# A change to a kernel

A Trainium2 kernel in Tile. Each change is traced through the code before it is run; then its result is given, and at the end why.

## The inputs

From the reference program:

~~~python
kernel_name = 'mk_macaron_d2_jaxref_r8_38b5b1'
~~~

The reference program's inputs, by name, type and shape:

~~~text
L0_attn_x: float32 [8, 256, 128]
L0_attn_w_q: float32 [128, 128]
L0_attn_w_k: float32 [128, 128]
L0_attn_w_v: float32 [128, 128]
L0_attn_w_o: float32 [128, 128]
L0_ffn_W_in: float32 [128, 128]
L0_ffn_in_norm_w: float32 [128]
L0_ffn_Wr: float32 [8, 128]
L0_ffn_expert_bias: float32 [8]
L0_ffn_Wg: float32 [8, 512, 128]
L0_ffn_Wu: float32 [8, 512, 128]
L0_ffn_Wd: float32 [8, 128, 512]
L0_ffn_enorm_w: float32 [8, 128]
L0_ffn_out_norm_w: float32 [128]
L0_ffn_W_out: float32 [128, 128]
L1_attn_W_uv: float32 [128, 256]
L1_attn_W_o: float32 [128, 128]
L1_attn_rpe_in_w: float32 [1, 32]
L1_attn_rpe_hid_w: float32 [3, 32, 32]
L1_attn_rpe_ln_g: float32 [3, 32]
L1_attn_rpe_ln_b: float32 [3, 32]
L1_attn_rpe_out_w: float32 [32, 128]
L1_attn_decay_gamma: float32 [128]
L1_ffn_W_r: float32 [128, 128]
L1_ffn_W_k: float32 [128, 128]
L1_ffn_W_v: float32 [128, 128]
L1_ffn_mu_r: float32 [128]
L1_ffn_mu_k: float32 [128]
~~~

## The kernel

This version passes the check below. Parts that the changes do not touch are left out, as marked.

~~~python
from contextlib import ExitStack
from functools import partial
import concourse.bass as bass
import concourse.tile as tile
from concourse import mybir
from concourse.bass import ts
from concourse.masks import make_identity
from concourse._compat import with_exitstack
F32 = mybir.dt.float32
AF = mybir.ActivationFunctionType
ALU = mybir.AluOpType
AX = mybir.AxisListType
PSUM = bass.MemoryType.PSUM
P = 128
B, S, D = 8, 256, 128
NCH = 4
TPC = 4
CT = TPC * P
H, HD = 16, 8
E, DFF = 8, 512
NFC = DFF // P
FEAT, LAYERS = 32, 3
RMS_EPS = 1.1920928955078125e-07
LN_EPS = 1e-05
GAMMA_LOW = 0.99
BIG = 1e30
I32 = mybir.dt.int32
NTOK = B * S
ROW = D + 1
# ... lines 30 to 37 stand in the diff
def macaron_kernel(ctx: ExitStack, tc: tile.TileContext, a: dict, out: bass.AP):
    nc = tc.nc
    const = ctx.enter_context(tc.tile_pool(name="const", bufs=1))
    resid = ctx.enter_context(tc.tile_pool(name="resid", bufs=1))
    norm = ctx.enter_context(tc.tile_pool(name="norm", bufs=2))
    small = ctx.enter_context(tc.tile_pool(name="small", bufs=4))
    xntp = ctx.enter_context(tc.tile_pool(name="xntp", bufs=4))
    psum = ctx.enter_context(tc.tile_pool(name="psum", bufs=1, space=PSUM))
    turn = {"bank": 0, "pair": 0}
    def bank(name, tag=None):
        if tag is None:
            tag = ("sa", "sb", "px", "py", "pz")[turn["bank"] % 5]
            turn["bank"] += 1
        if tag[0] == "p":
            return bank_pair(name, tag)[:, 0, :]
        return psum.tile([P, 512], F32, tag=tag, name=name)
# ... lines 54 to 57 left out
        return psum.tile([P, 2, 512], F32, tag=tag, name=name)
    ident = const.tile([P, P], F32, tag="ident", name="ident")
    make_identity(nc, ident)
    ln_eps = const.tile([P, 1], F32, tag="ln_eps", name="ln_eps")
    nc.gpsimd.memset(ln_eps, LN_EPS)
    mhalf = const.tile([P, 1], F32, tag="mhalf", name="mhalf")
    nc.gpsimd.memset(mhalf, -0.5)
    rms_eps = const.tile([P, 1], F32, tag="rms_eps", name="rms_eps")
    nc.gpsimd.memset(rms_eps, RMS_EPS)
    x_src = a["x"].rearrange("b (i p) c -> p (b i) c", p=P)
    out_dst = out.rearrange("b (i p) c -> p (b i) c", p=P)
    xs = [resid.tile([P, TPC, D], F32, tag=f"x{c}", name=f"x{c}") for c in range(NCH)]
    def load_x(c):
        nc.sync.dma_start(xs[c], x_src[:, ts(c, TPC), :])
    def pack(name, widths, rows=P):
        t = const.tile([rows, sum(widths)], F32, tag=name, name=name)
        nc.sync.dma_start(t, a[name])
        cuts, o = [], 0
        for w in widths:
            cuts.append(t[:, o : o + w])
# ... lines 78 to 101 stand in the diff
    )
    rpe_g = rpe_g.rearrange("p (l f) -> p l f", l=LAYERS)
    rpe_b = rpe_b.rearrange("p (l f) -> p l f", l=LAYERS)
    rpe_hid, rpe_out = pack("pack4", [LAYERS * FEAT, D], rows=FEAT)
    rpe_hid = rpe_hid.rearrange("p (l f) -> p l f", l=LAYERS)
    wq_t, wk_t, wv_t, wo_t, decay, dft, idft, rw_r, rw_k, rw_v, mu_r, mu_k, w_uv, w_go = pack(
        "pack5", [D, D, D, D, D, 2 * 512, 4 * S, D, D, D, 1, 1, 2 * D, D]
    )
    dft = dft.rearrange("p (i f) -> p i f", i=2)
    idft = idft.rearrange("p (q m) -> p q m", q=4)
    om_r = const.tile([P, 1], F32, tag="om_r", name="om_r")
    om_k = const.tile([P, 1], F32, tag="om_k", name="om_k")
    def fold_mu():
        for dst, src in ((om_r, mu_r), (om_k, mu_k)):
            nc.vector.tensor_scalar(dst, src, -1.0, 1.0, ALU.mult, ALU.add)
    def transpose_tiles(src, name):
        pt = bank(name)
        for t in range(TPC):
            nc.tensor.transpose(pt[:, ts(t, P)], src[:, t, :], ident)
        return pt
    def bc_last(ap, n):
        return ap.unsqueeze(len(ap.shape)).to_broadcast([*ap.shape, n])
    def layernorm_t(c, name):
        x = xs[c]
        mean = small.tile([P, TPC], F32, tag="mean", name=f"mean_{name}")
        nc.vector.tensor_reduce(mean, x, AX.X, ALU.add)
        nc.vector.tensor_scalar(mean, mean, 1.0 / D, None, ALU.mult)
        xn = norm.tile([P, TPC, D], F32, tag="xn", name=f"xn_{name}")
        nc.vector.tensor_sub(xn, x, bc_last(mean, D))
        rs = small.tile([P, TPC], F32, tag="lnrs", name=f"lnrs_{name}")
        inv_rms(xn, rs, f"ln_{name}", ln_eps)
        nc.vector.tensor_mul(xn, xn, bc_last(rs, D))
        pt = transpose_tiles(xn, f"pxn_{name}")
        xt = xntp.tile([P, CT], F32, tag="xnt", name=f"xnt_{name}")
        nc.scalar.copy(xt, pt)
        return xt
    def inv_rms(src, dst, name, eps=rms_eps):
        n = src.shape[1]
        sq = norm.tile([P, n, D], F32, tag="sq", name=f"sq_{name}")
        nc.scalar.activation(sq, src, AF.Square)
        nc.vector.tensor_reduce(dst, sq, AX.X, ALU.add)
        nc.scalar.activation(dst, dst, AF.Sqrt, bias=eps, scale=1.0 / D)
        nc.vector.reciprocal(dst, dst)
    def project(xt, w, name):
        pp = bank(name).rearrange("p (t d) -> p t d", t=TPC)
        for t in range(TPC):
            nc.tensor.matmul(pp[:, t, :], xt[:, ts(t, P)], w, start=True, stop=True)
        return pp
    def add_to_x(c, pp, factor):
        nc.vector.scalar_tensor_tensor(xs[c], pp, factor, xs[c], ALU.mult, ALU.add)
    tf = const.tile([P, 4, D], F32, tag="tf", name="tf")
    filt = const.tile([P, 2, D], F32, tag="filt", name="filt")
    rpe = ctx.enter_context(tc.tile_pool(name="rpe", bufs=2))
    def filter_pieces():
        st = {}
        def first():
            st["h"] = rpe.tile([P, 2, FEAT], F32, tag="h", name="rpe_h0")
            for i in range(2):
                nc.scalar.activation(st["h"][:, i, :], rpe_in, AF.Silu, scale=idx_col[:, i : i + 1])
        def normed(l):
            h = st["h"]
            bs = rpe.tile([P, 2, 6], F32, tag="st", name=f"rpe_st{l}")
# ... lines 164 to 172 left out
        def scaled(l):
# ... lines 174 to 179 left out
            row = [P, 2, FEAT]
# ... lines 181 to 183 left out
        def turned(name):
            src = st["hn"]
            pt = bank(f"prpe_{name}", "sa")[0:FEAT, 0:S]
            for i in range(2):
                nc.tensor.transpose(pt[:, ts(i, P)], src[:, i, :], ident)
            st["ht"] = rpe.tile([FEAT, S], F32, tag="ht", name=f"rpe_ht_{name}")
            nc.vector.tensor_copy(st["ht"], pt)
        def hidden(l):
            ph = bank(f"prh{l}", "sa")[:, 0 : 2 * FEAT].rearrange("p (i f) -> p i f", i=2)
            for i in range(2):
                nc.tensor.matmul(ph[:, i, :], st["ht"][:, ts(i, P)], rpe_hid[:, l, :], start=True, stop=True)
            st["h"] = rpe.tile([P, 2, FEAT], F32, tag="h", name=f"rpe_h{l + 1}")
            nc.scalar.activation(st["h"], ph, AF.Silu)
            st["hn"] = st["h"]
        def last():
            pp = bank("prt", "sa")[:, 0 : 2 * D].rearrange("p (i d) -> p i d", i=2)
            for i in range(2):
                nc.tensor.matmul(pp[:, i, :], st["ht"][:, ts(i, P)], rpe_out, start=True, stop=True)
            nc.vector.tensor_copy(filt, pp)
        pieces = [first]
        for l in range(LAYERS):
            pieces += [
                partial(normed, l),
                partial(scaled, l),
                partial(turned, f"n{l}"),
                partial(hidden, l),
            ]
        return pieces + [partial(turned, "out"), last]
    def decay_pieces():
        st = {}
        def base_():
            st["lg"] = rpe.tile([P, D], F32, tag="lg", name="lg")
            nc.scalar.activation(st["lg"], decay, AF.Tanh, scale=0.5)
            half = 0.5 * (1.0 - GAMMA_LOW)
            nc.vector.tensor_scalar(st["lg"], st["lg"], half, GAMMA_LOW + half, ALU.mult, ALU.add)
        def power():
            nc.scalar.activation(st["lg"], st["lg"], AF.Ln)
            dec = rpe.tile([P, 2, D], F32, tag="dec", name="dec")
            for i in range(2):
                nc.scalar.activation(dec[:, i, :], st["lg"], AF.Exp, scale=idx_col[:, i : i + 1])
            nc.vector.tensor_mul(filt, filt, dec)
        def transform():
            pf = bank("ptf", "sa").rearrange("p (q d) -> p q d", q=4)
            for q in range(4):
                for i in range(2):
                    nc.tensor.matmul(
                        pf[:, q, :], dft[:, i, ts(q, P)], filt[:, i, :], start=(i == 0), stop=(i == 1)
# ... lines 231 to 233 left out
    win_r = const.tile([P, D + E], F32, tag="win_r", name="win_r")
    wmean = const.tile([P, 1], F32, tag="wmean", name="wmean")
    nc.vector.tensor_reduce(wmean, win, AX.X, ALU.add)
    nc.vector.tensor_scalar(wmean, wmean, 1.0 / D, None, ALU.mult)
    nc.vector.tensor_scalar(win, win, wmean, None, ALU.subtract)
    wrn = const.tile([P, E], F32, tag="wrn", name="wrn")
    nc.vector.tensor_scalar(wrn, wr_t, inw, None, ALU.mult)
    pwr = bank("pwr", "sa")[:, 0 : D + E]
    nc.tensor.transpose(pwr[:, 0:D], win, ident)
    nc.tensor.matmul(pwr[:, D : D + E], win, wrn, start=True, stop=True)
    nc.scalar.copy(win_r, pwr)
    wout_o = const.tile([P, D], F32, tag="wout_o", name="wout_o")
    def fold_out():
        nc.vector.tensor_scalar(wout_o, wout_t, onw, 0.5, ALU.mult, ALU.mult)
    thr = tabc[:, 0 : E * E].rearrange("p (e j) -> p e j", e=E)
    upto = tabc[:, E * E : 2 * E * E].rearrange("p (e f) -> p e f", e=E)
    o = 2 * E * E
# ... lines 251 to 257 stand in the diff
    def dispatch(f, c, mp):
        n = f"f{f}_{c}"
        st = {}
        def turned():
            x = xs[c]
            pt = bank(f"pxt_{n}", "sa")
            for t in range(TPC):
                nc.tensor.transpose(pt[:, ts(t, P)], x[:, t, :], ident)
            st["xt"] = xntp.tile([P, CT], F32, tag="xnt", name=f"xnt_{n}")
            nc.scalar.copy(st["xt"], pt)
            st["u"] = mp.tile([P, TPC, D + E], F32, tag="u", name=f"u_{n}")
            st["ss"] = small.tile([P, TPC], F32, tag="ss", name=f"ss_{n}")
        def measured():
            x = xs[c]
            bs = small.tile([P, TPC, 6], F32, tag="ast", name=f"ast_{n}")
            mv = small.tile([P, TPC, 2], F32, tag="amv", name=f"amv_{n}")
# ... lines 274 to 277 left out
            st["z"] = small.tile([P, TPC], F32, tag="z", name=f"z_{n}")
            nc.vector.tensor_scalar(st["z"], mv[:, :, 1], RMS_EPS, RMS_EPS * LN_EPS, ALU.mult, ALU.add)
        def product(i):
            pp = bank(f"pin_{n}_{i}", "sa" if f else None)[:, 0 : 2 * (D + E)]
            pp = pp.rearrange("p (j d) -> p j d", j=2)
            for j in range(2):
                nc.tensor.matmul(
                    pp[:, j, :], st["xt"][:, ts(2 * i + j, P)], win_r, start=True, stop=True
                )
            u = st["u"][:, 2 * i : 2 * i + 2]
            nc.scalar.copy(u, pp)
            sq = norm.tile([P, 2, D], F32, tag="sq", name=f"sqin_{n}_{i}")
            for j in range(2):
                t = 2 * i + j
                nc.scalar.activation(
                    sq[:, j], u[:, j, 0:D], AF.Square, accum_out=st["ss"][:, t : t + 1]
                )
        def normed():
            ri = small.tile([P, TPC], F32, tag="ri", name=f"ri_{n}")
            nc.vector.scalar_tensor_tensor(ri, st["ss"], 1.0 / D, st["z"], ALU.mult, ALU.add)
# ... lines 298 to 311 stand in the diff
                st["lb"] = small.tile(sh, F32, tag="lb", name=f"lb_{n}")
                nc.vector.tensor_add(st["lb"], st["lg"], eb.unsqueeze(1).to_broadcast(sh))
                st["one"] = small.tile([P, TPC, 2, E], F32, tag="one", name=f"one_{n}")
            lb, one = st["lb"], st["one"]
            mx = small.tile([P, TPC], F32, tag=f"mx{k}", name=f"mx{k}_{n}")
            nc.vector.tensor_reduce(mx, lb, AX.X, ALU.max)
            eq = small.tile(sh, F32, tag=f"eq{k}", name=f"eq{k}_{n}")
            nc.vector.tensor_tensor(eq, lb, bc_last(mx, E), ALU.is_equal)
            nc.vector.tensor_mul(eq, eq, order.unsqueeze(1).to_broadcast(sh))
            nc.vector.tensor_reduce(mx, eq, AX.X, ALU.max)
            nc.vector.tensor_tensor(one[:, :, k, :], eq, bc_last(mx, E), ALU.is_equal)
            if k == 0:
                nc.vector.scalar_tensor_tensor(lb, one[:, :, 0, :], -BIG, lb, ALU.mult, ALU.add)
# ... lines 325 to 333 stand in the diff
                nc.tensor.matmul(
                    pr[:, t + 1 :, :],
                    ones,
                    mask[:, t : t + 1, :].to_broadcast([P, TPC - 1 - t, E]),
                    start=False,
# ... lines 339 to 381 stand in the diff
        cum = t_([P, E], "cum")
        nc.vector.tensor_reduce(cum, over, AX.X, ALU.add)
        sh = [P, NT, E]
        le = t_(sh, "le")
# ... lines 386 to 416 stand in the diff
        nc.vector.tensor_reduce(mx, lsel, AX.X, ALU.max)
        nc.vector.tensor_sub(g, lsel, bc_last(mx, 2))
        nc.scalar.activation(g, g, AF.Exp)
        nc.vector.tensor_reduce(mx, g, AX.X, ALU.add)
# ... lines 421 to 444 stand in the diff
            n = f"f{f}_{t}"
            pg = bank_pair(f"pg_{n}").rearrange("p i (k t) -> p (i k) t", k=2)
            for k in range(NFC):
                nc.tensor.matmul(pg[:, k, :], w[t][:, ts(k, P)], ht[t], start=True, stop=True)
            sg = mp.tile([P, NFC, TT], F32, tag="sg", name=f"sg_{n}", bufs=1)
            nc.scalar.activation(sg, pg, AF.Silu)
            return sg
        def up(t, sg):
            n = f"f{f}_{t}"
            pu = bank_pair(f"pu_{n}").rearrange("p i (k t) -> p (i k) t", k=2)
# ... lines 455 to 458 left out
            hg[t] = mp.tile([P, NFC, TT], F32, tag="hg", name=f"hg_{n}", bufs=2)
            nc.vector.tensor_mul(hg[t], pu, sg)
        def down(t):
            n = f"f{f}_{t}"
            py = bank(f"py_{n}", "sb")[:, 0 : 2 * D].rearrange("p (s d) -> p s d", s=2)
            for s in range(2):
                for k in range(NFC):
                    nc.tensor.matmul(
                        py[:, s, :],
                        hg[t][:, k, ts(s, P)],
                        w[t][:, 2 * DFF + k * D : 2 * DFF + k * D + D],
                        start=(k == 0),
                        stop=(k == NFC - 1),
                    )
            yrow = mp.tile([P, 2, ROW], F32, tag="yrow", name=f"yrow_{n}", bufs=2)
            sq = mp.tile([P, 2, D], F32, tag="ysq", name=f"ysq_{n}", bufs=2)
            for s in range(2):
                nc.scalar.activation(sq[:, s], py[:, s], AF.Square, accum_out=yrow[:, s, D : D + 1])
# ... lines 477 to 489 stand in the diff
                    oob_is_err=False,
                )
                tc.declare_no_dep(ins.ins, group=f"y2{f}", reason="rows of their own")
                tc.add_to_no_dep_group(f"y2{f}", ins.ins)
        for t in range(3):
            fetch_weights(t)
        for t in range(3):
            fetch_rows(t)
        turn_rows(0)
        for t in range(NT):
            sg = gate(t)
            if t + 1 < NT:
                turn_rows(t + 1)
            up(t, sg)
            if t < len(pieces):
                pieces[t]()
            if t > 0:
                down(t - 1)
            if t + 3 < NT:
                fetch_rows(t + 3)
                fetch_weights(t + 3)
        down(NT - 1)
    def combine(f, c, gates, y2, mp):
        n = f"f{f}_{c}"
        st = {}
        def fetch():
            st["y"] = mp.tile([P, 2, TPC, ROW], F32, tag="y", name=f"y_{n}", bufs=2)
            for k in range(2):
                r = k * NTOK + c * CT
                nc.sync.dma_start(st["y"][:, k], y2[r : r + CT, :].rearrange("(t p) c -> p t c", p=P))
        def sums():
            y = st["y"]
            st["cf"] = small.tile([P, 2, TPC], F32, tag="cf", name=f"cf_{n}")
            nc.vector.tensor_scalar(st["cf"], y[:, :, :, D], 1.0 / D, RMS_EPS, ALU.mult, ALU.add)
            half = mhalf.unsqueeze(2).to_broadcast([P, 2, TPC])
            nc.gpsimd.tensor_tensor(st["cf"], st["cf"], half, ALU.pow)
        def added():
            y, cf = st["y"], st["cf"]
            nc.vector.tensor_mul(cf, cf, gates[:, ts(c, TPC), :].rearrange("p t k -> p k t"))
            acc = norm.tile([P, TPC, D], F32, tag="acc", name=f"acc_{n}")
            for t in range(TPC):
                nc.vector.tensor_scalar(acc[:, t], y[:, 0, t, 0:D], cf[:, 0, t : t + 1], None, ALU.mult)
            for t in range(TPC):
                nc.vector.scalar_tensor_tensor(
                    acc[:, t], y[:, 1, t, 0:D], cf[:, 1, t : t + 1], acc[:, t], ALU.mult, ALU.add
                )
            st["acc"] = acc
        def turned():
            acc = st["acc"]
            pt = bank(f"pan_{n}", "sa")
            for t in range(TPC):
                nc.tensor.transpose(pt[:, ts(t, P)], acc[:, t, :], ident)
            st["at"] = norm.tile([P, CT], F32, tag="at", name=f"at_{n}")
            nc.scalar.copy(st["at"], pt)
            st["ss"] = small.tile([P, TPC], F32, tag="ss", name=f"oss_{n}")
            sq = norm.tile([P, TPC, D], F32, tag="sq", name=f"osq_{n}")
            for t in range(TPC):
                nc.scalar.activation(sq[:, t], acc[:, t], AF.Square, accum_out=st["ss"][:, t : t + 1])
        def produced():
            ri = small.tile([P, TPC], F32, tag="ri", name=f"ori_{n}")
            nc.vector.tensor_scalar(ri, st["ss"], 1.0 / D, RMS_EPS, ALU.mult, ALU.add)
            nc.gpsimd.tensor_tensor(ri, ri, mhalf.to_broadcast([P, TPC]), ALU.pow)
            pp = bank(f"pout_{n}", "sb" if f else "sa").rearrange("p (t d) -> p t d", t=TPC)
            for t in range(TPC):
                nc.tensor.matmul(pp[:, t, :], st["at"][:, ts(t, P)], wout_o, start=True, stop=True)
            st["ri"], st["pp"] = ri, pp
        def update():
            x = xs[c]
            for t in range(TPC):
                nc.vector.scalar_tensor_tensor(
                    x[:, t], st["pp"][:, t], st["ri"][:, t : t + 1], x[:, t], ALU.mult, ALU.add
                )
        return fetch, sums, added, turned, produced, update
    def stagger(chunks, lag):
        n = len(chunks[0])
        for s in range(lag * (len(chunks) - 1) + n):
            for c, stages in enumerate(chunks):
                if 0 <= s - lag * c < n:
# ... lines 568 to 575 stand in the diff
    vs = [const.tile([P, TPC, H, 32], F32, tag=f"v{i}", name=f"v{i}") for i in range(2)]
    ms = [const.tile([P, 2, H, 32], F32, tag=f"m{i}", name=f"m{i}") for i in range(2)]
    def constant_pieces():
        def lanes(t):
            tc.keep_in_program_order(nc.gpsimd.memset(t, 0.0))
            for gp in range(2):
                col = (HD + 1) * gp + HD
                ones_col = t[:, :, ts(gp, H // 2), col : col + 1]
                tc.keep_in_program_order(nc.gpsimd.memset(ones_col, 1.0))
        def clear(t):
            tc.keep_in_program_order(nc.gpsimd.memset(t, 0.0))
        def ones_row(t):
            row = onehot.unsqueeze(2).to_broadcast([P, 4, CT])
            tc.keep_in_program_order(nc.gpsimd.tensor_copy(t, row))
# ... lines 590 to 594 left out
    def attention(mixing, leaving):
        scale = HD**-0.5
        with tc.tile_pool(name="at2", bufs=2, reuse_waits="tile") as a2:
            lns, normed, flat, qkc, osbs, ccs, cts, ess, tops = ({} for _ in range(9))
            def norm_sums(c):
                x = xs[c]
                st = small.tile([P, TPC, 6], F32, tag="ast", name=f"ast_{c}")
                mv = small.tile([P, TPC, 2], F32, tag="amv", name=f"amv_{c}")
# ... lines 603 to 606 left out
                rs = small.tile([P, TPC], F32, tag="ars", name=f"ars_{c}")
                nc.vector.tensor_scalar(rs, mv[:, :, 1], LN_EPS, None, ALU.add)
                nc.gpsimd.tensor_tensor(rs, rs, mhalf.to_broadcast([P, TPC]), ALU.pow)
                lns[c] = mv, rs
            def norm_rows(c):
                mv, rs = lns[c]
                xn = norm.tile([P, TPC, D], F32, tag="xn", name=f"xn_a_{c}")
                for t in range(TPC):
                    nc.vector.tensor_scalar(
                        xn[:, t, :], xs[c][:, t, :], mv[:, t, 0:1], rs[:, t : t + 1], ALU.subtract, ALU.mult
                    )
                normed[c] = xn
            def turn_rows(c):
                pt = bank(f"pxn_a_{c}", "sa")
                for t in range(TPC):
                    nc.tensor.transpose(pt[:, ts(t, P)], normed[c][:, t, :], ident)
                xt = xntp.tile([P, CT], F32, tag="xnt", name=f"xnt_a_{c}")
                nc.scalar.copy(xt, pt)
                flat[c] = xt
            def to_heads(c, i):
                pp = bank(f"pqk_{c}_{i}", "sa")
                nc.tensor.matmul(pp, (wq_t, wk_t)[i], flat[c], start=True, stop=True)
                if i == 0:
                    qkc[c] = a2.tile([P, 2, CT], F32, tag="qkc", name=f"qkc_{c}")
                nc.scalar.copy(qkc[c][:, i], pp)
                if i == 1:
                    there = tc.dram_tile([P, 2, CT], F32, name=f"heads{c}")
# ... lines 634 to 637 left out
            def values(c):
                pv = bank(f"pv_{c}", "sa").rearrange("p (t d) -> p t d", t=TPC)
# ... lines 640 to 645 left out
            def turn_back(b):
                pt = bank(f"pot_{b}", "sa")
# ... lines 648 to 650 left out
                pt = pt.rearrange("p (n e) -> p n e", e=32)
                pt = pt[:, :, 0 : 2 * (HD + 1)].rearrange("p n (k d) -> p n k d", k=2)
# ... lines 653 to 656 left out
            def turn_heads(b):
                pc = bank(f"pcc_{b}", "sa")[:, 0:S]
                for i in range(2):
                    rows = ccs[b][:, ts(i, H // 2)].rearrange("p n k d -> p (n k d)")
# ... lines 661 to 705 left out
            def top(s, jp, sc):
# ... lines 707 to 709 left out
                nc.vector.tensor_reduce(m, sc, AX.X, ALU.max, negate=True)
            def turn_top(s):
                b, g, c, col = place(s)
                pt = bank_pair(f"pmt_{s}", "py")[:, 0, 0:S]
                for i in range(2):
                    nc.tensor.transpose(
                        pt[:, ts(i, P)],
                        ms[b % 2][:, i, ts(g, 4), :].rearrange("p h d -> p (h d)"),
                        ident,
                    )
                qa = a2.tile([P, S], F32, tag="qa", name=f"qa_{s}")
                nc.vector.tensor_add(qa, pt, qs[c][:, g, col : col + S])
                tops[s] = qa
            def power(s, jp, sc):
                es = a2.tile([P, 2, 2, S], F32, tag="es", name=f"es_{s}_{jp}", bufs=4)
                nc.scalar.activation(es, sc, AF.Exp, scale=scale)
                ess[s, jp] = es
            def average(s):
                b, g, c, _ = place(s)
                if g == 0:
                    average.po = bank(f"po_{b}", "sb").rearrange("p (g s) -> p g s", g=2)
# ... lines 731 to 742 left out
                    nc.scalar.copy(osbs[b], average.po)
            last = 4 * B
            first, second = ({s: [] for s in range(last + 8)} for _ in range(2))
            def at(s, one, two, *more):
                first[s] += [one] if one else []
                second[s] += [p for p in (two, *more) if p]
            for c in range(NCH):
                o = 8 * c
                b = 2 * c
                at(o + 6, partial(turn_back, b), partial(turn_heads, b))
# ... lines 753 to 759 stand in the diff
                    at(o + 15, None, half1)
# ... lines 761 to 777 stand in the diff
                    if c:
                        at(o - 2, None, None, sums)
                        at(o - 1, None, None, added)
                    else:
                        at(o, sums, added)
                    k = o if c else 1
                    at(k, turned, produced, update, partial(norm_sums, n))
                    at(k + 1, None, partial(norm_rows, n), partial(turn_rows, n))
                    at(o + 3, None, partial(to_heads, n, 0))
                    at(o + 4, partial(to_heads, n, 1), None)
                    at(o + 5, partial(values, n), None)
            decays = decay_pieces()
            at(2, None, None, decays[0])
            at(3, None, None, decays[1])
            at(5, None, None, decays[2])
# ... lines 793 to 829 left out
    def channel_mix(f, store=False):
        with tc.tile_pool(name=f"cm{f}", bufs=2) as cp:
            xts = [layernorm_t(c, f"c{f}_{c}") for c in range(NCH)]
            for c in range(NCH):
# ... lines 834 to 836 left out
                for name, mu, om in (("r", mu_r, om_r), ("k", mu_k, om_k)):
                    xm = cp.tile([P, 2, S], F32, tag=f"x{name}", name=f"x{name}_{n}")
                    nc.gpsimd.tensor_scalar(xm, xt, mu, None, ALU.mult)
                    nc.vector.scalar_tensor_tensor(
                        xm[:, :, 1:S], xt[:, :, 0 : S - 1], om, xm[:, :, 1:S], ALU.mult, ALU.add
                    )
                    mixed.append(xm.rearrange("p b s -> p (b s)"))
                pr = project(mixed[0], rw_r, f"pr_{n}")
# ... lines 845 to 856 left out
    def gated_conv():
        with tc.tile_pool(name="gc", bufs=2) as gp:
# ... lines 859 to 873 left out
            for hb in range(2):
                prod = gp.tile([P, 4, 4, D], F32, tag="prod", name=f"prod_{hb}")
                for k in range(2):
                    pf = bank_pair(f"pvf_{hb}_{k}")
                    for part in range(2):
                        for i in range(2):
                            nc.tensor.matmul(
                                pf[:, part, :],
                                dft[:, i, ts(2 * part + k, P)],
# ... lines 883 to 887 left out
                    sh = [P, 4, D]
                    tr = tf[:, k : k + 1, :].to_broadcast(sh)
                    ti = tf[:, 2 + k : 3 + k, :].to_broadcast(sh)
                    tmp = [gp.tile(sh, F32, tag=f"tmp{i}", name=f"tmp{i}_{hb}_{k}") for i in range(4)]
# ... lines 892 to 897 left out
                for cc in range(2):
                    c = 2 * hb + cc
                    po = bank(f"pgo_{c}")
                    for b in range(2):
                        for q in range(4):
                            nc.tensor.matmul(
                                po[:, ts(b, S)],
# ... lines 905 to 909 left out
                    uo = gp.tile([P, CT], F32, tag="uo", name=f"uo_{c}")
# ... lines 911 to 913 left out
    def both(*pieces):
        def run():
            for piece in pieces:
                piece()
        return run
    def combined(f, gates, y2, gp):
        chunks = [combine(f, c, gates, y2, gp) for c in range(NCH)]
# ... lines 921 to 923 left out
        return [(sums, both(rest[0], fetch), *rest[1:]) for fetch, (_, sums, *rest) in zip(ahead, chunks)]
    EN = mybir.EngineType
    y2s = [tc.dram_tile([2 * NTOK, ROW], F32, name=f"y2{f}") for f in range(2)]
    with tc.manual_schedule(engines={EN.PE, EN.DVE, EN.Activation, EN.SP}):
        with tc.tile_pool(name="rows0", bufs=2) as gp:
            stagger([dispatch(0, c, gp) for c in range(NCH)], 4)
            early, idle = filter_pieces(), [fold_out, fold_mu, *constant_pieces()]
            idle += [lambda: None] * (len(early) - len(idle))
            gates = run_experts(0, y2s[0], gp, [both(*two) for two in zip(early, idle)])
            mixed = combined(0, gates, y2s[0], gp)
            attention(mixed, [dispatch(1, c, gp) for c in range(NCH)])
            gates = run_experts(1, y2s[1], gp, [])
            stagger(combined(1, gates, y2s[1], gp), 2)
    channel_mix(0)
    gated_conv()
    channel_mix(1, store=True)
def _constants():
    import numpy as np
    t = np.arange(S)[:, None]
    angle = np.pi * ((2 * np.arange(S)[None, :] + 1) * t % 1024) / 512.0
    dft = np.concatenate([np.cos(angle), -np.sin(angle)], axis=1)
# ... lines 945 to 951 stand in the diff
            np.tile(TT * np.arange(E), E),
            (e[None, :] <= e[:, None]).reshape(-1),
            np.repeat(t, E),
            np.tile(e, NT),
            t,
        ]
    )
    onehot = np.zeros((P, 1))
# ... lines 960 to 969 stand in the diff
        "idx_col": np.concatenate([p, p + P], axis=1),
        "onehot": onehot,
    }
def kernel(**inputs):
    import numpy as np
    import concourse.bacc as bacc
    from concourse.bass_utils import run_bass_kernel_spmd
    i = {k: np.asarray(v) for k, v in inputs.items()}
    wd = i["L0_ffn_Wd"].reshape(E, D, NFC, P)
    c = _constants()
    def heads(w):
        return w.reshape(4, 4, HD, D).transpose(3, 1, 0, 2).reshape(D, D)
    def rows(v):
        return np.tile(v.reshape(1, -1), (P, 1))
    def side_by_side(*arrays):
        return np.concatenate([v.astype(np.float32) for v in arrays], axis=1)
    def col(v):
        return v.reshape(P, 1)
    laid = {
        "x": i["L0_attn_x"],
        "pack1": side_by_side(
            i["L0_ffn_W_in"],
            i["L0_ffn_Wr"].T,
            col(i["L0_ffn_in_norm_w"]),
            rows(i["L0_ffn_expert_bias"]),
            c["tri"],
            c["slot"],
# ... lines 997 to 1002 stand in the diff
            c["idx_col"],
            c["onehot"],
            rows(i["L1_attn_rpe_in_w"]),
            rows(i["L1_attn_rpe_ln_g"]),
            rows(i["L1_attn_rpe_ln_b"]),
            col(i["L0_ffn_out_norm_w"]),
            i["L0_ffn_W_out"].T,
        ),
        "pack4": side_by_side(
            i["L1_attn_rpe_hid_w"].transpose(1, 0, 2).reshape(FEAT, -1), i["L1_attn_rpe_out_w"]
        ),
        "pack5": side_by_side(
            heads(i["L0_attn_w_q"]),
            heads(i["L0_attn_w_k"]),
            i["L0_attn_w_v"].reshape(2, 2, 4, HD, D).transpose(4, 1, 0, 2, 3).reshape(D, D),
            i["L0_attn_w_o"].reshape(D, 2, 2, 4, HD).transpose(1, 3, 2, 4, 0).reshape(D, D),
            rows(i["L1_attn_decay_gamma"]),
            c["dft"],
            c["idft"],
            i["L1_ffn_W_r"].T,
            i["L1_ffn_W_k"].T,
            i["L1_ffn_W_v"].T,
# ... lines 1025 to 1029 left out
        "wall": np.concatenate(
            [
                i["L0_ffn_Wg"].transpose(0, 2, 1),
                i["L0_ffn_Wu"].transpose(0, 2, 1),
                wd.transpose(0, 3, 2, 1).reshape(E, P, DFF),
                np.broadcast_to(i["L0_ffn_enorm_w"][:, None, :], (E, P, D)),
            ],
            axis=2,
# ... lines 1038 to 1041 left out
    for name, v in laid.items():
        v = np.ascontiguousarray(v)
# ... lines 1044 to 1051 left out
~~~

## The check

Each version is built for the chip and then run in the instruction-level simulator with its race detector on. The run must end, and the outputs must be finite and agree with the reference within bounds. A version can fail by a data race, a semaphore race, a deadlock, NaN or inf, wrong values, a read of memory that it has not written, or a refusal by the build. The simulator fills memory that was never written with NaN and refuses most reads of bytes that still belong to an earlier tile. Tile gives a tile its slot at its first write; tiles of one tag take their slots in the order in which the code first writes them, while other ready work may be reordered; a deadlock over slots is found when the kernel is built.

## Change 1, to the kernel above

~~~diff
--- before.py
+++ after.py
@@ -30,8 +30,6 @@
 TT = 256
 NT = (2 * NTOK + E * (TT - 1)) // TT
 REGION = NTOK
-HS_ROWS = E * REGION + TT + 1
-FILL = 4
 FAR = 1 << 20
 WALL = 3 * DFF + D
 @with_exitstack
@@ -78,24 +76,16 @@
             o += w
         return cuts
     load_x(0)
-    win, wr_t, inw, eb, tri, slot, base, order, tokid = pack(
-        "pack1", [D, E, 1, E, P, 2, E, E, NCH * TPC * 2]
+    win, wr_t, inw, eb, tri, slot, base, order, tokid, iota = pack(
+        "pack1", [D, E, 1, E, P, 2, E, E, NCH * TPC * 2, P]
     )
-    tokid = tokid.rearrange("p (t k) -> p t k", k=2).bitcast(I32)
+    tokid = tokid.rearrange("p (t k) -> p t k", k=2)
     for c in range(1, NCH):
         load_x(c)
     ones = const.tile([P, P], F32, tag="ones", name="ones")
     nc.vector.memset(ones, 1.0)
-    zero = const.tile([P, FILL * ROW], F32, tag="zero", name="zero")
-    nc.vector.memset(zero, 0.0)
     warm = const.tile([P, 1], F32, tag="warm", name="warm")
     nc.scalar.activation(warm, rms_eps, AF.Sqrt)
-    hs = tc.dram_tile([HS_ROWS, ROW], F32, name="hs")
-    region = hs[1 : 1 + E * REGION, :].rearrange("(e r) w -> e r w", e=E)
-    region = region[:, 0 : 4 * TT, :].rearrange("e (p r) w -> e p (r w)", p=P // E)
-    for e in range(E):
-        some = zero[ts(e, P // E), :].unsqueeze(1).to_broadcast([P // E, 16, FILL * ROW])
-        nc.sync.dma_start(region[e].rearrange("p (i w) -> p i w", i=16), some)
     (tabc,) = pack("pack2", [2 * E * E + 2 * NT * E + NT])
     idx_col, onehot, rpe_in, rpe_g, rpe_b, onw, wout_t = pack(
         "pack3", [2, 1, FEAT, LAYERS * FEAT, LAYERS * FEAT, 1, D]
@@ -251,7 +241,8 @@
     tof = tabc[:, o : o + NT * E].rearrange("p (t e) -> p t e", t=NT)
     eof = tabc[:, o + NT * E : o + 2 * NT * E].rearrange("p (t e) -> p t e", t=NT)
     tid = tabc[:, o + 2 * NT * E :]
-    hrows = [const.tile([P, TPC, 2, ROW], F32, tag=f"hrow{c}", name=f"hrow{c}") for c in range(NCH)]
+    h = tc.dram_tile([NTOK, D], F32, name="h")
+    held = const.tile([P, P], F32, tag="held", name="held")
     lsel = const.tile([P, NCH * TPC, 2], F32, tag="lsel", name="lsel")
     macc = const.tile([P, NCH + 1, E], F32, tag="macc", name="macc")
     nc.vector.memset(macc[:, 0, :], 0.0)
@@ -298,14 +289,15 @@
             if f == 0:
                 nc.scalar.activation(ri, ri, AF.Sqrt)
                 nc.vector.reciprocal(ri, ri)
-                nc.vector.tensor_copy(hrows[c][:, :, :, D].bitcast(I32), tokid[:, ts(c, TPC)])
             else:
                 nc.gpsimd.tensor_tensor(ri, ri, mhalf.to_broadcast([P, TPC]), ALU.pow)
             st["lg"] = small.tile([P, TPC, E], F32, tag="lg", name=f"lg_{n}")
             nc.vector.tensor_mul(st["lg"], st["u"][:, :, D : D + E], bc_last(ri, E))
+            st["h"] = norm.tile([P, TPC, D], F32, tag="hrow", name=f"hrow_{n}")
             for t in range(TPC):
-                u = st["u"][:, t, 0:D].unsqueeze(1).to_broadcast([P, 2, D])
-                nc.scalar.activation(hrows[c][:, t, :, 0:D], u, AF.Copy, scale=ri[:, t : t + 1])
+                nc.scalar.activation(
+                    st["h"][:, t], st["u"][:, t, 0:D], AF.Copy, scale=ri[:, t : t + 1]
+                )
         def choice(k):
             sh = [P, TPC, E]
             if k == 0:
@@ -325,9 +317,8 @@
             else:
                 st["mask"] = small.tile(sh, F32, tag="mask", name=f"mask_{n}")
                 nc.vector.tensor_add(st["mask"], one[:, :, 0, :], one[:, :, 1, :])
-        def places():
-            sh, sh2 = [P, TPC, E], [P, TPC, 2, E]
-            one, mask = st["one"], st["mask"]
+        def ranks():
+            mask = st["mask"]
             pr = bank(f"prank_{n}", "sa" if f else "sb")[:, 0 : TPC * E].rearrange("p (t e) -> p t e", t=TPC)
             nc.tensor.matmul(pr, tri, mask, start=True, stop=False)
             for t in range(TPC - 1):
@@ -339,43 +330,64 @@
                     stop=False,
                 )
             nc.tensor.matmul(
-                pr, ones, macc[:, c : c + 1, :].to_broadcast(sh), start=False, stop=True
+                pr, ones, macc[:, c : c + 1, :].to_broadcast([P, TPC, E]), start=False, stop=True
             )
+            st["pr"] = pr
+            nc.sync.dma_start(h[ts(c, CT), :].rearrange("(t p) d -> p t d", p=P), st["h"])
             cnt = small.tile([P, E], F32, tag="cnt", name=f"cnt_{n}")
             nc.vector.tensor_reduce(cnt, mask.rearrange("p t e -> p e t"), AX.X, ALU.add)
             nc.vector.tensor_add(macc[:, c + 1, :], macc[:, c, :], cnt)
+        def places():
+            sh, sh2 = [P, TPC, E], [P, TPC, 2, E]
+            one = st["one"]
+            at = small.tile(sh, F32, tag="at_row", name=f"at_row_{n}")
+            nc.vector.tensor_add(at, st["pr"], base.unsqueeze(1).to_broadcast(sh))
             both = small.tile(sh2, F32, tag="both", name=f"both_{n}")
-            nc.vector.tensor_mul(both, st["lg"].unsqueeze(2).to_broadcast(sh2), one)
-            nc.vector.tensor_reduce(lsel[:, ts(c, TPC), :], both, AX.X, ALU.add)
-            at = small.tile(sh, F32, tag="at_row", name=f"at_row_{n}")
-            nc.vector.tensor_add(at, pr, base.unsqueeze(1).to_broadcast(sh))
             nc.vector.tensor_mul(both, at.unsqueeze(2).to_broadcast(sh2), one)
             pos = small.tile([P, TPC, 2], F32, tag="pos", name=f"pos_{n}")
             nc.vector.tensor_reduce(pos, both, AX.X, ALU.add)
-            st["posi"] = small.tile([P, TPC, 2], I32, tag="posi", name=f"posi_{n}")
-            nc.vector.tensor_copy(st["posi"], pos)
+            posi = small.tile([P, TPC, 2], I32, tag="posi", name=f"posi_{n}")
+            nc.vector.tensor_copy(posi, pos)
+            cut = small.tile([P, 2, TPC, 2], I32, tag="cut", name=f"cut_{n}")
+            nc.vector.tensor_scalar(cut[:, 0], posi, 7, None, ALU.logical_shift_right)
+            nc.vector.tensor_scalar(cut[:, 1], posi, P - 1, None, ALU.bitwise_and)
+            st["cut"] = small.tile([P, 2, TPC, 2], F32, tag="cutf", name=f"cutf_{n}")
+            nc.vector.tensor_copy(st["cut"], cut)
+            nc.vector.tensor_mul(both, st["lg"].unsqueeze(2).to_broadcast(sh2), one)
+            nc.vector.tensor_reduce(lsel[:, ts(c, TPC), :], both, AX.X, ALU.add)
         def rows():
-            for t in range(TPC):
-                for k in range(2):
-                    ins = nc.gpsimd.indirect_dma_start(
-                        out=hs,
-                        out_offset=bass.IndirectOffsetOnAxis(ap=st["posi"][:, t, k : k + 1], axis=0),
-                        in_=hrows[c][:, t, k, :],
-                        in_offset=None,
-                    )
-                    tc.declare_no_dep(ins.ins, group=f"hs{f}", reason="rows of their own")
-                    tc.add_to_no_dep_group(f"hs{f}", ins.ins)
+            blocks = norm.tile([P, 2 * TPC, P], F32, tag="blocks", name=f"blocks_{n}", bufs=1)
+            inside = norm.tile([P, 2 * TPC, P], F32, tag="inside", name=f"inside_{n}", bufs=1)
+            ph = bank(f"pheld_{n}", "sa" if f else "sb")[:, 0:P]
+            for i in range(2 * TPC):
+                t, k = divmod(i, 2)
+                nc.vector.tensor_scalar(
+                    blocks[:, i], iota, st["cut"][:, 0, t, k : k + 1], None, ALU.is_equal
+                )
+                nc.vector.tensor_scalar(
+                    inside[:, i],
+                    iota,
+                    st["cut"][:, 1, t, k : k + 1],
+                    tokid[:, c * TPC + t, k : k + 1],
+                    ALU.is_equal,
+                    ALU.mult,
+                )
+                nc.tensor.matmul(
+                    ph, blocks[:, i], inside[:, i], start=(i == 0), stop=(i == 2 * TPC - 1)
+                )
+            if c == 0:
+                nc.vector.tensor_copy(held, ph)
+            else:
+                nc.vector.tensor_add(held, ph, held)
         halves, choices = ([partial(p, i) for i in range(2)] for p in (product, choice))
-        return turned, *halves, measured, normed, *choices, places, rows
+        return turned, *halves, measured, normed, *choices, ranks, places, rows
     def table(f, mp):
         def t_(shape, name, dt=F32):
             return mp.tile(shape, dt, tag=f"tab_{name}", name=f"tab_{name}_{f}", bufs=1)
         pc = bank(f"pcnt_{f}", "sb")[:, 0:E]
         nc.tensor.matmul(pc, ones, macc[:, NCH, :], start=True, stop=True)
-        cnt = t_([P, E], "cnt")
-        nc.vector.tensor_copy(cnt, pc)
         over = t_([P, E, E], "over")
-        nc.vector.tensor_tensor(over, bc_last(cnt, E), thr, ALU.is_gt)
+        nc.vector.tensor_tensor(over, bc_last(pc, E), thr, ALU.is_gt)
         nt = t_([P, E], "nt")
         nc.vector.tensor_reduce(nt, over, AX.X, ALU.add)
         nc.vector.tensor_mul(over, nt.unsqueeze(1).to_broadcast([P, E, E]), upto)
@@ -386,31 +398,25 @@
         nc.vector.tensor_tensor(le, cum.unsqueeze(1).to_broadcast(sh), tof, ALU.is_le)
         et = t_([P, NT], "et")
         nc.vector.tensor_reduce(et, le, AX.X, ALU.add)
+        tab = t_([P, NT], "tab", I32)
+        nc.vector.tensor_scalar(tab, et, float(E - 1), None, ALU.min)
         nc.vector.tensor_mul(le, le, nt.unsqueeze(1).to_broadcast(sh))
         j = t_([P, NT], "j")
         nc.vector.tensor_reduce(j, le, AX.X, ALU.add)
         nc.vector.tensor_sub(j, tid, j)
-        nc.vector.tensor_scalar(le[:, :, 0], et, float(E), None, ALU.is_lt)
-        nc.vector.tensor_mul(j, j, le[:, :, 0])
-        nc.vector.tensor_scalar(j, j, float(TT), None, ALU.mult)
-        tab = t_([P, 2, NT], "tab", I32)
-        row = t_([P, NT], "row")
-        near = t_([P, NT], "near")
-        nc.vector.tensor_scalar(near, et, float(E - 1), None, ALU.min)
-        nc.vector.scalar_tensor_tensor(row, near, float(REGION), j, ALU.mult, ALU.add)
-        nc.vector.tensor_scalar(tab[:, 0, :], row, 1.0, None, ALU.add)
-        nc.vector.tensor_copy(tab[:, 1, :], near)
-        nc.vector.tensor_tensor(le, bc_last(et, E), eof, ALU.is_equal)
-        nc.vector.tensor_mul(le, le, cnt.unsqueeze(1).to_broadcast(sh))
-        left = t_([P, NT], "left")
-        nc.vector.tensor_reduce(left, le, AX.X, ALU.add)
-        nc.vector.tensor_sub(left, left, j)
-        free = t_([P, NT, 2], "free")
-        nc.vector.tensor_tensor(free, bc_last(left, 2), slot.unsqueeze(1).to_broadcast([P, NT, 2]), ALU.is_le)
-        far = t_([P, 2, NT, 2], "far", I32)
-        nc.vector.tensor_scalar(far[:, 0], free, -float(FAR - 1), float(FAR - 1), ALU.mult, ALU.add)
-        nc.vector.tensor_scalar(far[:, 1], free, float(FAR), None, ALU.mult)
-        return tab, far
+        nc.vector.scalar_tensor_tensor(j, et, float(REGION // TT), j, ALU.mult, ALU.add)
+        sel = t_([P, NT, 2], "sel")
+        for s in range(2):
+            nc.vector.tensor_scalar(sel[:, :, s], j, slot[:, s : s + 1], None, ALU.is_equal)
+        pi = bank(f"pidx_{f}", "sb")[:, 0 : 2 * NT]
+        nc.tensor.matmul(pi, held, sel.rearrange("p t s -> p (t s)"), start=True, stop=True)
+        idx = t_([P, 2 * NT], "idx", I32)
+        nc.vector.tensor_scalar(idx, pi, -1.0, None, ALU.add)
+        src = t_([P, 2 * NT], "src", I32)
+        nc.vector.tensor_scalar(src, idx, NTOK - 1, None, ALU.bitwise_and)
+        dst = t_([P, 2 * NT], "dst", I32)
+        nc.vector.tensor_scalar(dst, idx, FAR - 1, None, ALU.bitwise_and)
+        return tab, src, dst
     def weigh_up(f, mp):
         g = mp.tile([P, NCH * TPC, 2], F32, tag="gates", name=f"gates_{f}", bufs=1)
         mx = mp.tile([P, NCH * TPC], F32, tag="gmx", name=f"gmx_{f}", bufs=1)
@@ -421,24 +427,29 @@
         nc.vector.reciprocal(mx, mx)
         nc.vector.tensor_mul(g, g, bc_last(mx, 2))
         return g
-    def experts(f, tab, far, y2, mp, pieces):
+    def experts(f, tab, src, dst, y2, mp, pieces):
         SP = mybir.EngineType.SP
         hst, w, ht, hg = {}, {}, {}, {}
         def fetch_weights(t):
             n = f"f{f}_{t}"
-            e = nc.values_load(tab[0:1, 1, t : t + 1], engines=[SP], min_val=0, max_val=E - 1)
+            e = nc.values_load(tab[0:1, t : t + 1], engines=[SP], min_val=0, max_val=E - 1)
             w[t] = mp.tile([P, WALL], F32, tag="w", name=f"w_{n}", bufs=4)
             nc.sync.dma_start(w[t], a["wall"][bass.ds(e, 1), :, :].rearrange("o p f -> p (o f)"))
         def fetch_rows(t):
             n = f"f{f}_{t}"
-            row = nc.values_load(tab[0:1, 0, t : t + 1], engines=[SP], min_val=1, max_val=HS_ROWS - TT)
-            hst[t] = mp.tile([P, 2, ROW], F32, tag="hst", name=f"hst_{n}", bufs=4)
-            nc.sync.dma_start(hst[t], hs[bass.ds(row, TT), :].rearrange("(s p) c -> p s c", p=P))
+            hst[t] = mp.tile([P, 2, D], F32, tag="hst", name=f"hst_{n}", bufs=4)
+            for s in range(2):
+                nc.gpsimd.indirect_dma_start(
+                    out=hst[t][:, s, :],
+                    out_offset=None,
+                    in_=h,
+                    in_offset=bass.IndirectOffsetOnAxis(ap=src[:, 2 * t + s : 2 * t + s + 1], axis=0),
+                )
         def turn_rows(t):
             n = f"f{f}_{t}"
             pt = bank(f"pht_{n}", "sa")[:, 0:TT]
             for s in range(2):
-                nc.tensor.transpose(pt[:, ts(s, P)], hst[t][:, s, 0:D], ident)
+                nc.tensor.transpose(pt[:, ts(s, P)], hst[t][:, s, :], ident)
             ht[t] = mp.tile([P, TT], F32, tag="ht", name=f"ht_{n}", bufs=2)
             nc.vector.tensor_scalar(ht[t], pt, inw, None, ALU.mult)
         def gate(t):
@@ -477,13 +488,10 @@
             nc.vector.tensor_mul(
                 yrow[:, :, 0:D], py, w[t][:, 3 * DFF : WALL].unsqueeze(1).to_broadcast([P, 2, D])
             )
-            idx = mp.tile([P, 2], I32, tag="idx", name=f"idx_{n}", bufs=3)
-            nc.vector.tensor_tensor(idx, hst[t][:, :, D].bitcast(I32), far[:, 0, t, :], ALU.bitwise_and)
-            nc.vector.tensor_tensor(idx, idx, far[:, 1, t, :], ALU.bitwise_or)
             for s in range(2):
                 ins = nc.gpsimd.indirect_dma_start(
                     out=y2,
-                    out_offset=bass.IndirectOffsetOnAxis(ap=idx[:, s : s + 1], axis=0),
+                    out_offset=bass.IndirectOffsetOnAxis(ap=dst[:, 2 * t + s : 2 * t + s + 1], axis=0),
                     in_=yrow[:, s, :],
                     in_offset=None,
                     bounds_check=2 * NTOK - 1,
@@ -568,8 +576,8 @@
                     stages[s - lag * c]()
     def run_experts(f, y2, gp, pieces):
         with tc.tile_pool(name=f"moe{f}", bufs=2, reuse_waits="tile") as mp:
-            tab, far = table(f, gp)
-            experts(f, tab, far, y2, mp, pieces)
+            tab, src, dst = table(f, gp)
+            experts(f, tab, src, dst, y2, mp, pieces)
         return weigh_up(f, gp)
     qks = [const.tile([P, 2, 4, CT], F32, tag=f"qk{i}", name=f"qk{i}") for i in range(2)]
     qs, ks = [t[:, 0] for t in qks], [t[:, 1] for t in qks]
@@ -753,7 +761,7 @@
                 at(o + 7, partial(out_heads, b), None)
                 at(o + 10, partial(turn_back, b + 1), partial(turn_heads, b + 1))
                 at(o + 11, partial(out_heads, b + 1), None)
-                turned, half0, half1, measured, normed_, choice0, choice1, places, rows = leaving[c]
+                turned, half0, half1, measured, normed_, choice0, choice1, ranks, places, rows = leaving[c]
                 if c < NCH - 2:
                     at(o + 12, None, turned)
                     at(o + 13, None, half0, measured)
@@ -761,17 +769,17 @@
                     at(o + 16, None, None, normed_)
                     at(o + 18, None, None, choice0)
                     at(o + 19, None, None, choice1)
-                    at(o + 20, None, None, places)
+                    at(o + 20, None, None, ranks, places)
                     at(o + 21, None, None, rows)
                 elif c == NCH - 2:
                     at(o + 12, turned, half0, measured)
                     at(o + 13, half1, None, normed_)
                     at(o + 14, None, choice0)
-                    at(o + 15, None, choice1, places, rows)
+                    at(o + 15, None, choice1, ranks, places, rows)
                 else:
                     at(o + 12, turned, half0, measured)
                     at(o + 13, half1, normed_, choice0, choice1)
-                    at(o + 14, places, rows)
+                    at(o + 14, ranks, places, rows)
                 if c + 1 < NCH:
                     n = c + 1
                     sums, added, turned, produced, update = mixing[n]
@@ -945,7 +953,7 @@
     p = np.arange(P)[:, None]
     e = np.arange(E)
     tok = np.arange(NCH * TPC)[None, :, None] * P + p[:, :, None]
-    tokid = np.concatenate([tok, tok + NTOK], axis=2).astype(np.int32).reshape(P, -1)
+    tokid = np.concatenate([tok, tok + NTOK], axis=2).reshape(P, -1) + 1
     t = np.arange(NT)
     table = np.concatenate(
         [
@@ -960,10 +968,11 @@
     onehot[HD::32] = 1.0
     return {
         "tri": p < p.T,
-        "slot": np.concatenate([p, p + P], axis=1),
-        "base": np.tile(REGION * e + 1, (P, 1)),
+        "slot": np.concatenate([p, p - 1], axis=1) / 2,
+        "base": np.tile(REGION * e, (P, 1)),
         "order": np.tile(E - e, (P, 1)),
-        "tokid": tokid.view(np.float32),
+        "tokid": tokid,
+        "iota": np.tile(p.T, (P, 1)),
         "tabc": np.tile(table, (P, 1)),
         "dft": dft.reshape(2, P, 512).transpose(1, 0, 2).reshape(P, -1),
         "idft": (dft.T / S).reshape(4, P, S).transpose(1, 0, 2).reshape(P, -1),
@@ -997,6 +1006,7 @@
             c["base"],
             c["order"],
             c["tokid"],
+            c["iota"],
         ),
         "pack2": c["tabc"].astype(np.float32),
         "pack3": side_by_side(
~~~

### Trace

1. The hunks, in order.
- Constants: `HS_ROWS` and `FILL` go.
- pack1: gains `iota` of width P; `tokid` loses its bitcast. `zero`, the DRAM tile `hs` and its fill DMAs go.
- Tiles: the four `hrows` go; DRAM `h` [2048,128] and `held` [P,P] arrive.
- `normed`: writes `st["h"]`, tag `hrow`, in `norm` (bufs 2).
- `places` splits into `ranks` (PSUM `pr`, DMA into `h`) and `places` (tags `cut`, `cutf`).
- `rows`: the scatter becomes one-hot matmuls into `ph`, summed into `held`.
- `table`: returns `tab`, `src`, `dst`; new PSUM tile `pi`, tag `sb`.
- `experts`: a GpSimd gather fills `hst`; `dst` drives the scatter.
- Attention schedule, numpy constants, pack1 layout.

2. Constants against slices. The host appends `c["iota"]` after `c["tokid"]`, matching the widths list. `np.tile(p.T, (P, 1))` is [128,128]. `tokid` is (P,32) plus 1, cast to float by `side_by_side`, so 1..4096 as real fp32 numbers. `slot` is p/2 and (p-1)/2, both exact. The change of `tokid` from bits to values goes with the removal of the bitcasts.

3. Positions. E*REGION = 8*2048 = 16384 = 128*128. A token chooses an expert at most once, so a rank is at most 2047, and `pos` = rank + 2048e lies in 0..16383 now that `base` has lost its +1. Position 0 gives block 0, inside 0; 5000 gives 39 and 8; 16383 gives 127 and 127. `cut` comes from int32 `posi` with `logical_shift_right` and `bitwise_and`, int32 in and out, and is copied to fp32 before the comparisons. Can the integer immediate be misread? The Trainium skill says bit-vector mode takes an immediate as a raw 32-bit pattern, so the integers 7 and 127 must be encoded as integers. They are written as Python ints beside int32 tensors; how the builder encodes them is not printed. This stays a small open risk.

4. `rows`. For each of 8 (t,k), `blocks[:, i]` is iota == block and `inside[:, i]` is (iota == inside)*id. The pointer scalars `cut` and `tokid` are both fp32 [P,1], so they share a dtype, as VectorE requires of two in one instruction. The matmul is blocks.T @ inside, so ph[block, inside] sums the ids; start is at i=0, stop at i=7, one 512-byte row in one bank. Positions differ, so each cell receives one id and zeros elsewhere. Chunk 0 copies all of `held`, chunks 1..3 add. There is no unwritten cell, and f=1 starts afresh through `if c == 0`.

5. `table`. For tile t, `et` counts experts finished and `j` is the tile number within its expert. Then j becomes 8*et + j, since REGION//TT = 8. `sel[p,t,0]` holds at p = 2j, `sel[p,t,1]` at p = 2j+1. `held` as stationary contracts over blocks, so pi[inside, (t s)] is the id at that position. First tile of expert 0: blocks 0 and 1. Expert 3, second tile: j = 25, blocks 50 and 51. An unused tile has et = 8, j at least 64, while slot reaches 63.5, so no block matches and pi = 0. NT = 6136//256 = 23, so pi has 46 columns.

6. Empty slots. idx = -1; -1 & 2047 = 2047, a valid row of `h`; -1 & 1048575 = 1048575, above `bounds_check=2 * NTOK - 1`, with `oob_is_err=False`. Real ids: 4095 & 2047 = 2047 and dst 4095. The second choice of token 5 has idx 2053, src 5, dst 2053, the row that `combine` reads at k*NTOK. Every y2 row is therefore written once. An empty lane gathers finite data, and its output is dropped.

7. Row order in `h`. The DMA uses "(t p) d -> p t d" at `ts(c, CT)`, so token is 512c + 128t + p, equal to `tok`. All four chunks write all 2048 rows before the expert stage. Are gathers ordered after these DMAs? `h` is a Tile DRAM tile named as `in_=h` in full, and no no-dep group covers it; Tile tracks read-after-write, and write-after-read for the f=1 writes. The removed hs group leaves no orphan wait.

8. PSUM life of `pr` at f=0. It now spans two stages on `sb`. With lag 4, chunk 0 runs ranks at step 7, places at 8, rows at 9. Chunk 1 runs measured and normed at 7 and 8, chunk 2 `turned` on `sa` at 8. The products that take `sb` run at steps 2 and 13. At step 9 chunk 0's `rows` is called before chunk 2's product, and the `at` addition in `places` has already read `pr`. The last chunk runs 19, 20, 21 with nothing on `sb` between; `pc` and `pi` follow, `pc` read by `over` before `pi` is written. No cycle.

9. `pr` at f=1, tag `sa`. For c=0,1 ranks and places sit side by side in `second` at steps 20 and 28; for c=2 at 31 likewise. For c=3, `at(o + 14, ranks, places, rows)` puts ranks in `first[38]` and places in `second[38]`. Could another `sa` tile fall between, leaving PE waiting on a later DVE read? The printed `at` calls leave step 38 otherwise empty: output pieces end at 35, mixing pieces at 21, decays at 5, and scores belong to s below 32. The loop that runs the lists is left out. Even an intervening `sa` tile would need DVE to wait on PE before it reached the `at` addition. Nothing printed does so.

10. Other slots. `hrow` has two buffers: at f=0 chunk c's DMA is at stage 7 and chunk c+2's normed is 8 steps after its own. At f=1 normed runs at 16, 24, 29, 37 and DMAs at 20, 28, 31, 38; the third write at 29 waits for the DMA at 20. `blocks` and `inside` with one buffer wait only for the prior chunk's matmuls. `hst` with 4 buffers: fetch t+3 reuses t-1, whose transpose is already in program order. `small` tags hold at most two chunks in 4 buffers.

11. Operands and space. `over` takes one PSUM input, `pc`, beside SBUF `thr`; `at` and `held` also take one each. GpSimd touches only SBUF and DRAM. The gather is issued from GpSimd, as the Trainium skill requires of indirect DMA. Removed: 16512 bytes of `hrows` and 2064 of `zero` per partition; added: about 13.3 KB plus small tags. The total shrinks.

12. Weighing. No fault follows from the printed lines. The riskiest new access is the gather of `h` through `src`; it is closed by `NTOK - 1, None, ALU.bitwise_and` for bounds and by the full `in_=h` for order. The residue is the integer immediates and the unseen loop around step 38. The forecast is a pass.

Verdict before the run: it passes the check (chance of passing: 83 in 100).

### Result

The version passed the check.

## Why change 1 passed

A near version deadlocked:

~~~text
DeadlockException: Deadlock detected!
Tile pxt_f1_1_3392 (needed by I-3393, InstMatmult from kernel.py::256) is waiting for a slot of tag 'sa' of pool 'psum' (bufs=1); all of that tag's slots are held by prank_f1_0_3382.
If the tiles on a line above must be live at the same time, raise bufs= for their tag or give some of them another tag.
  line 1059, in kernel: with tile.TileContext(nc) as tc:
~~~

From that version to this one:

~~~diff
--- before.py
+++ after.py
@@ -770,7 +770,6 @@
                     at(o + 18, None, None, choice0)
                     at(o + 19, None, None, choice1)
-                    at(o + 20, None, None, ranks)
-                    at(o + 21, None, None, places)
-                    at(o + 22, None, None, rows)
+                    at(o + 20, None, None, ranks, places)
+                    at(o + 21, None, None, rows)
                 elif c == NCH - 2:
                     at(o + 12, turned, half0, measured)
~~~

The tightest place is the `pr` tile of `ranks`. At f=1 `bank(f"prank_{n}", "sa" if f else "sb")` takes tag `sa`, and `psum` has `bufs=1`. The slot is free again only after the last read, `nc.vector.tensor_add(at, st["pr"], base.unsqueeze(1).to_broadcast(sh))`, which the change left in `places` while it moved the writes of `pr` into `ranks`. No other `sa` tile may therefore be first written between the two calls if DVE has to wait on PE work behind that write before it reaches this read.

For chunk 0, `at(o + 20, None, None, ranks, places)` puts both in the same list, next to each other. Chunk 1's `turned` comes from `at(o + 12, None, turned)` with o = 8, also step 20, and is added to that list later. So the order is `ranks`, `places`, `turned`, and the read of `pr` stands before `pxt_f1_1` asks for the slot.

In the near version `places` waited for step 21. The order became `ranks` of chunk 0, `turned` of chunk 1, then `places`. Its message says this: `pxt_f1_1_3392` waits for tag `sa`, held by `prank_f1_0_3382`. The reader that would free the slot stood later in an order that `tc.manual_schedule` likely holds fixed. The rule, one slot per tag until the last reader, comes from the code and the message. The build found the deadlock, so no program reached a chip.

The trace in hindsight. Step 9 decided it: ranks and places "sit side by side in `second`" for chunks 0 and 1. It did not name `turned` of chunk 1, which shares step 20 and whose tile blocked in the near version.

Step 9 is right on "mixing pieces at 21": n runs to 3 and o to 16, so `values` at o + 5 reaches 21, and `out_heads` ends at 35 as step 9 says.

Step 11 is right on "about 13.3 KB": `blocks` and `inside` take 8,192 bytes, `hrow` 4,096, `held` and `iota` 1,024, together 13,312 bytes, which agrees.

Steps 3 and 9 left doubts, the integer immediates and the left-out loop; the pass settles both for the simulator.

To carry over. When a change splits a stage so that a single-buffered PSUM tile is written in one piece and last read in another, list every piece the schedule places between them, later chunks' pieces in the same step included, and check that none first writes a tile of that tag.
